# A change to a kernel

A Trainium2 kernel in raw Bass. Each change is traced through the code before it is run; then its result is given, and at the end why.

## The inputs

The reference program's inputs, by name, type and shape:

~~~text
L0_attn_x: float32 [2, 2048, 256]
L0_attn_qkv_w: float32 [768, 256]
L0_attn_qkv_b: float32 [768]
L0_attn_out_w: float32 [256, 256]
L0_attn_out_b: float32 [256]
L0_ffn_router_w0: float32 [256, 32]
L0_ffn_wg0: float32 [32, 256, 128]
L0_ffn_wu0: float32 [32, 256, 128]
L0_ffn_wd0: float32 [32, 128, 256]
L0_ffn_router_w1: float32 [256, 32]
L0_ffn_wg1: float32 [32, 256, 128]
L0_ffn_wu1: float32 [32, 256, 128]
L0_ffn_wd1: float32 [32, 128, 256]
L1_attn_Wq: float32 [256, 256]
L1_attn_Wk: float32 [256, 256]
L1_attn_Wv: float32 [256, 256]
L1_attn_Wb: float32 [256, 16]
L1_attn_Wg: float32 [256, 16]
L1_attn_Wo: float32 [256, 256]
L1_attn_bo: float32 [256]
L1_attn_ln1_g: float32 [256]
L1_attn_ln1_b: float32 [256]
L1_attn_ln2_g: float32 [256]
L1_attn_ln2_b: float32 [256]
L1_attn_w1: float32 [256, 1024]
L1_attn_b1: float32 [1024]
L1_attn_w2: float32 [1024, 256]
L1_attn_b2: float32 [256]
L1_ffn_norm_g: float32 [256]
L1_ffn_norm_b: float32 [256]
L1_ffn_slot_g: float32 [256]
L1_ffn_slot_b: float32 [256]
L1_ffn_scale: float32 [1]
L1_ffn_slot_embeds: float32 [16, 64, 256]
L1_ffn_Wg: float32 [16, 256, 512]
L1_ffn_bg: float32 [16, 512]
L1_ffn_Wu: float32 [16, 256, 512]
L1_ffn_bu: float32 [16, 512]
L1_ffn_Wd: float32 [16, 512, 256]
L1_ffn_bd: float32 [16, 256]
~~~

## The kernel

This version passes the check below. Parts that the changes do not touch are left out, as marked.

~~~python
from contextlib import ExitStack
import numpy as np
import concourse.bass as bass
from concourse import mybir
F32 = mybir.dt.float32
BF16 = mybir.dt.bfloat16
I32 = mybir.dt.int32
U32 = mybir.dt.uint32
ALU = mybir.AluOpType
ACT = mybir.ActivationFunctionType
X = mybir.AxisListType.X
P = 128
D = 256
KD = D // P
B = 2
S = 2048
T = B * S
NT = T // P
ST = S // P
H = 16
# ... lines 21 to 27 left out
    def at(self, t, j=None):
        return t * self.per + (self.ahead * self.per + (self.per if j is None else j))
    def before(self, t, back=None):
# ... lines 31 to 33 left out
    def __init__(self, sems, per=1, soft=False):
        self.sems, self.per, self.primed, self.ring = sems, per, 0 if soft else 32, len(sems)
# ... lines 36 to 38 left out
    def at(self, t, p):
        step = 32 // self.ring
        return t * (step * self.per) + (self.primed + 32 - step * p) * self.per
# ... lines 42 to 50 left out
def staged(eng, n, *stages, first=0, unroll=2, alone=None):
    lag = len(stages) - 1 if alone is None else alone
    def peeled(r):
        for s, stage in enumerate(stages):
            if 0 <= r - s < n:
                stage(first + r - s, (r - s) % unroll)
    passes = (n - lag) // unroll
    for r in range(lag):
        peeled(r)
    with eng.Fori(0, passes) as i:
        for r in range(lag, lag + unroll):
            for s, stage in enumerate(stages):
                stage(i * unroll + (first + r - s), (r - s) % unroll)
    for r in range(lag + unroll * passes, n + len(stages) - 1):
        peeled(r)
class Semaphores:
# ... lines 67 to 72 left out
    def take(self, name, soft=False):
        if soft:
            return self.lasting.enter_context(self.nc.semaphore(name))
# ... lines 76 to 85 left out
class Phase:
    def __init__(self, nc, name, sems):
        self.nc, self.name, self.sems, self.ctx = nc, name, sems, ExitStack()
# ... lines 89 to 93 left out
    def sb(self, name, shape, dt=F32):
        return self.ctx.enter_context(self.nc.sbuf_tensor(f"{self.name}_{name}", shape, dt))
    def ps(self, name, shape, dt=F32):
        return self.ctx.enter_context(self.nc.psum_tensor(f"{self.name}_{name}", shape, dt))
    def sem(self, name, soft=False):
        return self.sems.take(f"{self.name}_{name}", soft)
    def steps(self, name, per=1, ahead=2):
        return Steps(self.sem(name), per, ahead)
    def transfers(self, name, per=1, soft=False, ring=2):
        return Transfers([self.sem(f"{name}{p}", soft) for p in range(ring)], per, soft)
# ... lines 104 to 117 left out
GT = 4
GP = GT * P
# ... lines 120 to 122 left out
def layer_norm(v, t, steps, roots, src, dst, stats, mv, veps, rstd, gate, twice=False):
# ... lines 124 to 146 left out
def phase_qkv(nc, sems, x, qkv_w, qkv_b, rope, qk_sb, v_sb, ident):
# ... lines 148 to 151 left out
    N = NT // GT
    PAIRS = 3
    BN = 2 * GT + 1
    with Phase(nc, "qkv", sems) as ph:
# ... lines 156 to 172 left out
        ps_t = [ph.ps(f"ps_t{k}", [P, GP]) for k in range(KD)]
# ... lines 174 to 183 left out
        turned = ph.sem("turned")
# ... lines 185 to 191 left out
        def _(sp):
            def load(t):
# ... lines 194 to 297 left out
        def _(pe):
# ... lines 299 to 306 left out
            def turn(t):
# ... lines 308 to 358 left out
def phase_attention(nc, sems, qk_sb, v_sb, out_sb, ident, ident_bf, zeros, slots_x, slots_y, zeroed):
# ... lines 360 to 371 left out
    RING = 2
    SCALE = float(HD) ** -0.5
    KINDS = 4
# ... lines 375 to 383 left out
    with Phase(nc, "att", sems) as ph:
# ... lines 385 to 387 left out
        k_t = ph.sb("k_t", [P, 2, S], BF16)
# ... lines 389 to 408 left out
        turned = ph.steps("turned", KINDS)
# ... lines 410 to 799 left out
G = 2
GE = G * E
TOPK = 2
# ... lines 803 to 805 left out
def phase_route(nc, sems, x, o_sb, out_w, out_b, routers, x1_sb, xn_sb, lg_sb, top_val, top_idx, ident,
                w_gu, first_experts, w_landed):
    N = NT // GT
    with Phase(nc, "route", sems) as ph:
# ... lines 810 to 850 left out
        def _(sp):
# ... lines 852 to 856 left out
            def load(t, p):
# ... lines 858 to 914 left out
        def _(act):
# ... lines 916 to 930 left out
            def keep_x(t, p):
# ... lines 932 to 936 left out
                nc.scalar.copy(flat(x1_sb[:, bass.ds(t * GT, GT), :]), flat(x1[:, p, :, :])).then_inc(kept_xn.sem, 1)
                nc.scalar.copy(flat(xn_sb[:, bass.ds(t * GT, GT), :]), flat(xn[:, p, :, :])).then_inc(kept_xn.sem, 1)
# ... lines 939 to 971 left out
def phase_slots(nc, sems, lg_sb, top_val, top_idx, weight, pos, tile_expert, xn_sb, slots_x, scattered):
    TE = SLOT_TILES + 1
    with Phase(nc, "slots", sems) as ph:
# ... lines 975 to 979 left out
        before = ph.sb("before", [P, NT + 1, GE], BF16)
# ... lines 981 to 1070 left out
            did(v.tensor_copy(pos[:, :, :, :], pos_f[:, :, :, :]), "pos")
# ... lines 1072 to 1112 left out
        def _(pool):
# ... lines 1114 to 1117 left out
            pool.memset(ones[:, :], 1.0).then_inc(made, 1)
            pool.memset(tri[:, :], 1.0).then_inc(made, 1)
            pool.wait_ge(made, 4)
            pool.affine_select(out=tri[:, :], in_=tri[:, :], compare_op=ALU.is_gt, fill=0.0, base=0,
                               pattern=[[1, P]], channel_multiplier=-1).then_inc(made, 1)
            pool.nop().then_inc(made, 1)
            pool.wait_ge(step, n["pos"])
            scatter_tokens(pool, 0, 0, SCATTERS_EARLY, xn_sb, pos, slots_x, scattered[0])
# ... lines 1126 to 1135 stand in the diff
    for n in range(rows // (2 * P)):
        sp.dma_start(view[n], zeros[:, 0:2 * D]).then_inc(zeroed, 16)
    for g in range(G):
        end = (g + 1) * (SLOTS + P)
        sp.dma_start(slots_y[end - P:end, :], zeros[:, 0:D]).then_inc(zeroed, 16)
ZEROINGS = G * (SLOTS + P) // (2 * P) + G
def load_gate_up(sp, w_gu, wg, wu, landed):
    for k in range(KD):
        for i, w in enumerate((wg, wu)):
            sp.dma_start(w_gu[:, k, :, i, :], w[:, k * P:(k + 1) * P, :].rearrange("e p h -> p e h")).then_inc(landed, 16)
# ... lines 1146 to 1149 left out
def phase_experts(nc, sems, g, w_gu, w_d, next_w_d, weights, next_down, w_landed, down_landed, xn_sb, pos, scattered,
                  slots_x, slots_y, tile_expert, x1_sb, weight, ident):
    N = SLOT_TILES
    base = g * (SLOTS + P)
    with Phase(nc, f"experts{g}", sems) as ph:
# ... lines 1155 to 1160 left out
        ps_t = [ph.ps(f"ps_t{i}", [P, 512]) for i in range(2)]
# ... lines 1162 to 1172 left out
        turned = ph.steps("turned", ahead=2 * GT)
# ... lines 1174 to 1181 left out
        stored = ph.transfers("stored")
        block = ph.block()
        @block.sync
        def _(sp):
# ... lines 1186 to 1190 left out
            def load_chunk(c):
                own = slice(c * CHUNK, (c + 1) * CHUNK)
                for k in range(KD):
                    for i, w in enumerate((wg, wu)):
                        sp.dma_start(w_gu[:, k, own, i, :],
                                     w[own, k * P:(k + 1) * P, :].rearrange("e p h -> p e h")).then_inc(chunk_landed[c], 16)
            sp.wait_ge(scattered[g], 16 * SCATTERS)
            def load(t, p):
                sp.wait_ge(turned.sem, turned.at(t * GT - GT - 1))
                hold(sp, gate)
                sp.dma_start(xs[:, p * GT:(p + 1) * GT, :],
                             slots_x[bass.ds(t * GP + base, GP), :].rearrange("(n q) c -> q n c", q=P)).then_inc(x_landed.sems[p], 32)
                if g and isinstance(t, int):
                    for c in CHUNKS_BEHIND.get(t, ()):
                        load_chunk(c)
            def store(t, p):
                sp.wait_ge(y_ready.sem, y_ready.at(t * GT + GT - 1))
                hold(sp, gate)
                sp.dma_start(slots_y[bass.ds(t * GP + base, GP), :].rearrange("(n q) c -> q n c", q=P),
                             y[:, p * GT:(p + 1) * GT, :]).then_inc(stored.sems[p], 32)
            def idle(t, p):
                pass
            staged(sp, N // GT, load, idle, store, alone=2 + len(CHUNKS_BEHIND) // 2 * 2 if g else None)
            for t in (N // GT - 2, N // GT - 1):
                sp.wait_ge(stored.sems[t % 2], stored.at(t, t % 2))
        @block.gpsimd
        def _(pool):
            if g == 0:
                scatter_tokens(pool, 0, SCATTERS_EARLY, SCATTERS, xn_sb, pos, slots_x, scattered[0])
                pool.wait_ge(h_t_ready.sem, h_t_ready.at(LOOPS_RUNNING))
                scatter_tokens(pool, 1, 0, SCATTERS, xn_sb, pos, slots_x, scattered[1])
                pool.wait_ge(scattered[1], 16 * SCATTERS)
                pool.dma_start(next_w_d[:, :, :], next_down.rearrange("e h d -> h e d")).then_inc(down_landed[1], 16)
                return
            def fetch(i):
                t, k = divmod(i, TOPK)
                if i >= BACKS:
                    pool.wait_ge(back_added, i - BACKS + 1)
                pool.indirect_dma_start(out=back[:, i % BACKS, :], out_offset=None, in_=slots_y[0:SLOTS + P, :],
                                        in_offset=bass.IndirectOffsetOnAxis(ap=pos[:, t, 0, k:k + 1], axis=0)
                                        ).then_inc(back_landed[i % BACKS], 16)
            def add(i):
                t, k = divmod(i, TOPK)
                pool.wait_ge(back_landed[i % BACKS], 16 * (i // BACKS + 1))
                pool.tensor_scalar(back[:, i % BACKS, :], back[:, i % BACKS, :], weight[:, t, 0, k:k + 1], None,
# ... lines 1236 to 1239 left out
                pool.tensor_tensor(x1_sb[:, t, :], back[:, i % BACKS, :], x1_sb[:, t, :], ALU.add).then_inc(back_added, 1)
# ... lines 1241 to 1245 left out
            pool.wait_ge(back_added, SCATTERS)
        @block.tensor
        def _(pe):
# ... lines 1249 to 1255 left out
            def turn_x(t, p):
# ... lines 1257 to 1259 left out
                mm.then_inc(turned.sem, 1)
# ... lines 1261 to 1281 left out
        def _(act):
            for s in (x_ready, silu, y_ready):
                s.prime(act)
            def keep_x(t, p):
                act.wait_ge(turned.sem, turned.at(t))
                nc.scalar.copy(x_t[:, p % 2, :, :].rearrange("q k n -> q (k n)"), ps_t[p % 2][:, 0:D]).then_inc(x_ready.sem, 1)
# ... lines 1288 to 1290 left out
            def idle(t, p):
# ... lines 1292 to 1297 left out
            staged(act, N, keep_x, activate, idle, keep_y, unroll=2 * GT)
        @block.vector
        def _(v):
            for s in (h_ready, h_t_ready):
                s.prime(v)
            def multiply(t, p):
                v.wait_ge(silu.sem, silu.at(t))
                v.tensor_tensor(h[:, p % 2, :], gs[:, p % 2, :], ps_g[p % 2][:, HID:2 * HID], ALU.mult).then_inc(h_ready.sem, 1)
            def keep_h(t, p):
                v.wait_ge(h_turned.sem, h_turned.at(t))
# ... lines 1308 to 1314 stand in the diff
    with Phase(nc, "comb", sems) as ph:
        w_in = ph.sb("w_in", [P, KD, PW])
        w_s = ph.sb("w_s", [P, KD, PW])
# ... lines 1318 to 1320 left out
        bias = ph.sb("bias", [P, PW])
# ... lines 1322 to 1326 left out
        stats = ph.sb("stats", [P, GT, 6])
        mv = ph.sb("mv", [P, GT, 2])
        veps = ph.sb("veps", [P, 2, GT])
# ... lines 1330 to 1336 stand in the diff
        length = ph.sb("length", [P, GT * H])
        inv_len = ph.sb("inv_len", [P, GT * H])
        ps_t = [ph.ps(f"ps_t{k}", [P, GP]) for k in range(KD)]
# ... lines 1340 to 1346 left out
        y_landed = ph.transfers("y_landed", GT * NY, soft=True)
# ... lines 1348 to 1353 left out
        turned = ph.steps("turned", KD)
# ... lines 1355 to 1361 left out
        stored = ph.transfers("stored")
        block = ph.block()
        @block.sync
        def _(sp):
            stored.prime(sp)
            for i, w in enumerate(w_qkv):
                sp.dma_start(w_in[:, :, i * D:(i + 1) * D], w.rearrange("(k p) c -> p k c", p=P)).then_inc(consts_in, 16)
            for i, w in enumerate(w_bg):
                sp.dma_start(w_in[:, :, 3 * D + i * H:3 * D + (i + 1) * H], w.rearrange("(k p) c -> p k c", p=P)).then_inc(consts_in, 16)
            with nc.allow_non_contiguous_dma("two short columns"):
                sp.dma_start(g_col[:, :], ln_g.rearrange("(k p) -> p k", p=P)).then_inc(consts_in, 16)
                sp.dma_start(b_col[:, :], ln_b.rearrange("(k p) -> p k", p=P)).then_inc(consts_in, 16)
            def store(t, p):
                sp.wait_ge(k_done.sem, k_done.at(t))
                hold(sp, gate)
                sp.wait_ge(sigmoid.sem, sigmoid.at(t))
# ... lines 1378 to 1385 stand in the diff
            pool.memset(neg_half[:, :, :], -0.5).then_inc(set_up, 1)
            pool.wait_ge(set_up, 1)
            def fetch(t):
                p = t % 2
                pool.wait_ge(added.sem, added.before(t))
                for iy in range(GT * NY):
                    i, y = divmod(iy, NY)
                    pool.indirect_dma_start(
                        out=y_in[:, p, i, y, :], out_offset=None, in_=slots_y,
                        in_offset=bass.IndirectOffsetOnAxis(ap=pos[:, t * GT + i, G - 1, y:y + 1], axis=0)
# ... lines 1396 to 1406 left out
        def _(v):
# ... lines 1408 to 1446 left out
            def add_bias(t, p, tiles):
                for i in tiles:
                    v.wait_ge(projected.sem, projected.at(t, i + 1))
                    v.tensor_tensor(pr[:, p, i, :], ps_p[(t + i) % 3][:, 0:PW], bias[:, :], ALU.add).then_inc(proj_kept.sem, 1)
# ... lines 1451 to 1470 left out
            for t in range(N + 2):
# ... lines 1472 to 1481 left out
                if t < N:
                    v.wait_ge(roots.sem, roots.at(t))
                    v.wait_ge(turned.sem, turned.before(t))
# ... lines 1485 to 1491 left out
        def _(pe):
# ... lines 1493 to 1500 left out
            def turn_and_project(t, p):
                pe.wait_ge(norm_h.sem, norm_h.at(t))
                pe.wait_ge(h_ready.sem, h_ready.before(t, 1))
                for k in range(KD):
                    for i in range(GT):
                        mm = pe.transpose(ps_t[k][:, i * P:(i + 1) * P], hn[:, p, i, k * P:(k + 1) * P], ident[:, :])
                    mm.then_inc(turned.sem, 1)
# ... lines 1508 to 1518 left out
        def _(act):
            for s in (weights_at, kept, h_ready, root_k, sigmoid, squared):
                s.prime(act)
            def fetch(t):
                act.wait_ge(added.sem, added.before(t))
                hold(act, gate)
                nc.scalar.copy(w_c[:, t % 2, :].rearrange("q (n k) -> q n k", k=NY), weight[:, t * GT:(t + 1) * GT, G - 1, :]).then_inc(weights_at.sem, 1)
            def keep_x(t, p):
                act.wait_ge(added.sem, added.at(t))
                hold(act, gate)
                nc.scalar.copy(flat(x1_sb[:, t * GT:(t + 1) * GT, :]), flat(x2[:, p, :, :])).then_inc(kept.sem, 1)
            def keep_h(t, p):
                act.wait_ge(projected.sem, projected.before(t, 1))
                for k in range(KD):
                    act.wait_ge(turned.sem, turned.at(t, k + 1))
                    nc.scalar.copy(h_t[:, k, :], ps_t[k][:, :]).then_inc(h_ready.sem, 1)
                act.wait_ge(norm_z.sem, norm_z.at(t))
                hold(act, gate)
                nc.scalar.copy(flat(z_sb[:, t * GT:(t + 1) * GT, :]), flat(z[:, p, :, :])).then_inc(kept.sem, 1)
            def square(t, p):
                act.wait_ge(proj_kept.sem, proj_kept.at(t))
                act.wait_ge(k_done.sem, k_done.at(t - 1, 1))
                nc.scalar.activation(sq[:, :, :], pr[:, p, :, D:2 * D], ACT.Square).then_inc(squared.sem, 1)
                nc.scalar.activation(pr[:, p, :, 3 * D:PW], pr[:, p, :, 3 * D:PW], ACT.Sigmoid).then_inc(sigmoid.sem, 1)
# ... lines 1543 to 1546 left out
            for t in range(N + 2):
# ... lines 1548 to 1550 left out
                    fetch(t + 1)
                if t < N:
                    keep_x(t, t % 2)
                if t >= 2:
# ... lines 1555 to 1567 stand in the diff
        qk_in = ph.sb("qk_in", [P, 2, 2 * D])
        k_t = ph.sb("k_t", [P, 2, KD, P])
        rhs = ph.sb("rhs", [P, 2, 2 * KD, HC, 2, 32])
        tmp = ph.sb("tmp", [P, 2, 2, 8, CL])
        out = ph.sb("out", [P, 2, 2, 2, 8, CL])
        bg = ph.sb("bg", [P, B, CL, 2 * H])
        beta = ph.sb("beta", [P, 2, HR, CL])
        g = ph.sb("g", [P, 2, HR, CL])
        gam = ph.sb("gam", [P, HR, CL])
        fac = ph.sb("fac", [P, B, CL, 2, H])
        ps_t = [ph.ps(f"ps_t{i}", [P, 2 * KD, P]) for i in range(2)]
        ps_g = [ph.ps(f"ps_g{i}", [P, 2, GP]) for i in range(2)]
        gate = ph.sem("gate")
        set_up = ph.sem("set_up")
        landed = ph.transfers("landed")
        turned = ph.steps("turned")
        kept = ph.steps("kept", 3)
        grams = ph.steps("grams", 2)
        halved = ph.steps("halved", 2)
        selected = ph.steps("selected", 4)
        stored = ph.transfers("stored")
        bg_in = ph.sem("bg_in")
        cleared = ph.sem("cleared")
# ... lines 1591 to 1595 left out
        block = ph.block()
        def idle(t, p):
            pass
        @block.sync
# ... lines 1600 to 1611 stand in the diff
                sp.dma_start(gram[bass.ds(t * P, P), :], out[:, p].rearrange("q a b x i -> q (a b x i)")).then_inc(stored.sems[p], 32)
            staged(sp, NT, load, idle, store)
            for b in range(B):
                sp.wait_ge(facs.sem, facs.at(2 * b + 1))
                sp.dma_start(factors[b * S:(b + 1) * S].rearrange("(n t) a h -> n (t a h)", t=CL),
                             fac[:, b].rearrange("q t a h -> q (t a h)")).then_inc(fac_out, 16)
            for t in (NT - 2, NT - 1):
                sp.wait_ge(stored.sems[t % 2], stored.at(t, t % 2))
            sp.wait_ge(fac_out, 16 * B)
        @block.gpsimd
        def _(pool):
            for s in (gates, decays, decayed, facs):
                s.prime(pool)
            pool.memset(decay[:, :, :, :, :], 0.0).then_inc(cleared, 1)
            pool.memset(gains[:, :, :, :, :], 0.0).then_inc(cleared, 1)
            pool.wait_ge(cleared, 2)
            for t in range(CL):
                pool.memset(decay[:, :, t, :, t], 1.0).then_inc(cleared, 1)
                pool.memset(gains[:, :, t, :, t], 1.0).then_inc(cleared, 1)
            pool.wait_ge(bg_in, 16 * B)
            pool.wait_ge(cleared, 2 + 2 * CL)
            for r in range(2 * B):
                b, p = divmod(r, 2)
                pool.wait_ge(decayed.sem, decayed.before(r))
                for i in range(2):
                    own = slice(4 * i, 4 * i + 4)
                    pool.tensor_copy(g[:, p, own, :].rearrange("q (f e) t -> q f e t", f=2),
                                     by_head(bg[:, b, :, H:2 * H], p, i)).then_inc(gates.sem, 1)
                    pool.tensor_copy(beta[:, p, own, :].rearrange("q (f e) t -> q f e t", f=2),
                                     by_head(bg[:, b, :, 0:H], p, i)).then_inc(gates.sem, 1)
# ... lines 1642 to 1657 left out
                for i in range(2):
# ... lines 1659 to 1661 left out
                    pool.tensor_copy(by_head(fac[:, b, :, 1, :], p, i),
                                     decay[:, r, :, own, CL - 1].rearrange("q t (f e) -> q f e t", f=2)).then_inc(facs.sem, 1)
            pool.wait_ge(facs.sem, facs.at(2 * B - 1))
        @block.tensor
        def _(pe):
            for s in (turned, grams):
                s.prime(pe)
            def turn(t, p):
                pe.wait_ge(landed.sems[p], landed.at(t, p))
                pe.wait_ge(kept.sem, kept.before(t))
                for x in range(2 * KD):
                    mm = pe.transpose(ps_t[p][:, x, :], qk_in[:, p, x * P:(x + 1) * P], ident[:, :])
                mm.then_inc(turned.sem, 1)
            def multiply(t, p):
                pe.wait_ge(kept.sem, kept.at(t))
                for pair in range(2):
                    pe.wait_ge(selected.sem, selected.at(t - 1, 2 * pair + 2))
                    hold(pe, gate)
                    for a in range(2):
                        for half in range(KD):
                            cols = slice((a * KD + half) * 64, (a * KD + half + 1) * 64)
                            for i in range(2):
                                r = 32 * (2 * pair + i)
                                for c in range(HC):
                                    mm = pe.matmul(ps_g[pair][32 * c:32 * c + 32, i, cols],
                                                   k_t[r:r + 32, p, half, 32 * c:32 * c + 32],
                                                   rhs[r:r + 32, p, (1 - a) * KD + half, c, :, :].rearrange("q e i -> q (e i)"),
                                                   start=True, stop=True, skip_group_check=True)
                    mm.then_inc(grams.sem, 1)
            staged(pe, NT, turn, multiply)
        @block.scalar
        def _(act):
            kept.prime(act)
            act.wait_ge(set_up, 3)
            def keep(t, p):
                act.wait_ge(turned.sem, turned.at(t))
                act.wait_ge(grams.sem, grams.before(t))
                nc.scalar.copy(k_t[:, p, :, :], ps_t[p][:, KD:2 * KD, :]).then_inc(kept.sem, 1)
                for e in range(2):
                    nc.scalar.activation(rhs[:, p, :, :, e, :].rearrange("q x c i -> q x c i"),
                                         ps_t[p][:, :, :].rearrange("q x (c i) -> q x c i", i=32),
                                         ACT.Copy, scale=halves[:, e:e + 1]).then_inc(kept.sem, 1)
            staged(act, NT, keep)
        @block.vector
        def _(v):
# ... lines 1707 to 1710 left out
            for e in range(2):
                v.tensor_reduce(halves[:, e:e + 1], by_block[:, e:CPT:2], X, ALU.add).then_inc(set_up, 1)
            v.wait_ge(set_up, 3)
            def select(t, p):
                v.wait_ge(stored.sems[p], stored.before(t, p))
                for pair in range(2):
                    got = ps_g[pair][:, :, 0:256].rearrange("q r (x i) -> q r x i", i=32)
                    v.wait_ge(grams.sem, grams.at(t, pair + 1))
                    v.tensor_scalar(tmp[:, pair], got[:, :, :, 0:CL], halves[:, 0:1], None, ALU.mult).then_inc(halved.sem, 1)
                    v.wait_ge(halved.sem, halved.at(t, pair + 1))
                    for i in range(2):
                        v.scalar_tensor_tensor(out[:, p, pair, i], got[:, i, :, CL:2 * CL], halves[:, 1:2], tmp[:, pair, i],
                                               ALU.mult, ALU.add).then_inc(selected.sem, 1)
# ... lines 1724 to 1733 stand in the diff
        landed = ph.transfers("landed")
        sums = ph.steps("sums", 2)
        t_ts = ph.steps("t_ts", CL - 1 + 2 * (CL - 2))
        stored = ph.transfers("stored", 2)
        block = ph.block()
        def rows(x, r):
            return x[r // 2 * S:(r // 2 + 1) * S]
        @block.sync
        def _(sp):
            for s in (landed, stored):
                s.prime(sp)
            def load(r):
                p = r % 2
                sp.wait_ge(sums.sem, sums.before(r))
                sp.dma_start(g_in[:, p].rearrange("q t r a x -> q t (r a x)"),
                             rows(gram, r).rearrange("(n t) c -> n t c", t=CL)[:, :, p * 2 * LW:(p + 1) * 2 * LW]).then_inc(landed.sems[p], 32)
            def store(r):
# ... lines 1751 to 1753 left out
                sp.dma_start(dst[:, :, 1, p, :], decay[:, r].rearrange("q j h t -> q j (h t)")).then_inc(stored.sems[p], 32)
# ... lines 1755 to 1764 left out
        def _(v):
# ... lines 1766 to 1772 left out
            for r in range(ROUNDS):
                p = r % 2
                v.wait_ge(landed.sems[p], landed.at(r, p))
                v.wait_ge(stored.sems[p], stored.before(r, p))
                for a, scale in ((0, gains), (1, decay)):
                    two = scale[:, r].rearrange("q j (r h) t -> q j r (h t)", r=2)
                    v.tensor_tensor(two, g_in[:, p, :, :, a, :], two, ALU.mult).then_inc(sums.sem, 1)
# ... lines 1780 to 1793 left out
def phase_mix(nc, sems, proj, t_p, factors, halves, w_q, gam_col, u_o, k_end, ident):
    LOADS = 4
    HALF = H // 2
    with Phase(nc, "mix", sems) as ph:
        pr = ph.sb("pr", [P, LOADS, PW])
# ... lines 1799 to 1811 left out
        ps_t = [ph.ps(f"ps_t{i}", [P, GP]) for i in range(2)]
# ... lines 1813 to 1818 left out
        landed = ph.transfers("landed", 3, ring=LOADS)
# ... lines 1820 to 1828 left out
        turned = ph.steps("turned")
        w_q_kept = ph.steps("w_q_kept", KD)
        stored = ph.transfers("stored", 2, ring=LOADS)
        block = ph.block()
        def idle(t, p):
# ... lines 1834 to 1838 left out
        def _(sp):
            for s in (landed, stored):
                s.prime(sp)
            with nc.allow_non_contiguous_dma("the decay at each chunk's end"):
                sp.dma_start(ends[:, :, :], factors.rearrange("(i n t) a h -> n i t a h", i=B, t=CL)[:, :, CL - 1, 0, :]).then_inc(ends_in, 16)
            def load(t, p):
# ... lines 1845 to 1852 left out
                sp.dma_start(pr[:, p, :], proj[bass.ds(t * P, P), :]).then_inc(landed.sems[p], 32)
                sp.dma_start(tp_in[:, p].rearrange("q x t -> q (x t)"),
                             t_p[bass.ds(t * P, P)].rearrange("n a r x -> n (a r x)")).then_inc(landed.sems[p], 32)
                sp.dma_start(fac_in[:, p].rearrange("q a h -> q (a h)"),
                             factors[bass.ds(t * P, P)].rearrange("n a h -> n (a h)")).then_inc(landed.sems[p], 32)
            def store(t, p):
# ... lines 1859 to 1868 left out
            for t in range(NT - LOADS, NT):
                sp.wait_ge(stored.sems[t % LOADS], stored.at(t, t % LOADS))
        @block.gpsimd
        def _(pool):
# ... lines 1873 to 1880 left out
            def scale_kv(t, p):
                beta = pr[:, p, 3 * D:3 * D + H]
                pool.wait_ge(landed.sems[p], landed.at(t, p))
# ... lines 1884 to 1899 left out
        def _(pe):
# ... lines 1901 to 1930 left out
            def turn(t, p):
# ... lines 1932 to 1937 left out
                mm.then_inc(turned.sem, 1)
            staged(pe, NT, first, second, turn)
        @block.scalar
        def _(act):
            for s in (wide_t, wide_p, x_kept, w_q_kept):
                s.prime(act)
            def widen(p, places, done):
                for e in range(2):
                    nc.scalar.activation(wide[:, p % 2, places, e, :], tp_in[:, p, places, :], ACT.Copy, scale=halves[:, e:e + 1]).then_inc(done.sem, 1)
            def widen_t(t, p):
                act.wait_ge(landed.sems[p], landed.at(t, p))
                act.wait_ge(firsts.sem, firsts.before(t))
                widen(p, slice(0, H), wide_t)
            def keep_x(t, p):
# ... lines 1952 to 1955 left out
                act.wait_ge(turned.sem, turned.before(t))
                for a in range(2):
                    nc.scalar.copy(nat[:, p % 2, a, :, :], ps_x[p % 2].rearrange("q (h a d) -> q h a d", a=2, d=HD)[:, :, a, :]).then_inc(x_kept.sem, 1)
            def keep_w_q(t, p):
                act.wait_ge(turned.sem, turned.at(t))
                hold(act, gate)
                for half in range(KD):
                    nc.scalar.copy(w_q[:, half, bass.ds(t * CPT, CPT), :, :],
                                   ps_t[p % 2][:, half * 2 * P:(half + 1) * 2 * P].rearrange("q (a n t) -> q n a t", a=2, t=CL)).then_inc(w_q_kept.sem, 1)
# ... lines 1965 to 1970 left out
        def _(v):
# ... lines 1972 to 1977 left out
            def keep_y(t, p):
# ... lines 1979 to 1981 left out
                v.wait_ge(turned.sem, turned.before(t))
# ... lines 1983 to 1986 left out
def phase_chain(nc, sems, w_q, gam_col, halves, u_o, k_end, o_dram, ident, load_next):
    N = NCB // CB
    SETS = B * KD
    with Phase(nc, "chain", sems) as ph:
# ... lines 1991 to 2010 left out
        stored = ph.transfers("stored", SETS)
        block = ph.block()
        def idle(t, p):
            pass
        @block.sync
        def _(sp):
# ... lines 2017 to 2019 left out
            def load(t, p):
# ... lines 2021 to 2023 left out
                for s in range(SETS):
                    b, half = divmod(s, KD)
                    sp.dma_start(k_in[32 * s:32 * s + CL, p, :, :],
                                 k_end.rearrange("(n t) x -> n t x", t=CL)[bass.ds(t * CB + b * NCB, CB)][:, :, half * P:(half + 1) * P].rearrange("n t x -> t n x")).then_inc(k_landed.sems[p], 32)
            def store(t, p):
# ... lines 2029 to 2031 left out
                for s in range(SETS):
                    b, half = divmod(s, KD)
# ... lines 2034 to 2039 left out
        def _(act):
            u_landed.prime(act)
            def load(t, p):
# ... lines 2043 to 2045 left out
                for s in range(SETS):
                    b, half = divmod(s, KD)
                    rows = u_o.rearrange("(n t) a x -> n t a x", t=CL)[bass.ds(t * CB + b * NCB, CB)]
                    for a in range(2):
                        act.dma_start(u_in[32 * s + CL * a:32 * s + CL * (a + 1), p, :, :],
                                      rows[:, :, a, half * P:(half + 1) * P].rearrange("n t x -> t n x")).then_inc(u_landed.sems[p], 32)
            staged(act, N, load)
        @block.gpsimd
        def _(pool):
# ... lines 2055 to 2058 left out
            def fetch(t, p):
# ... lines 2060 to 2062 left out
                for s in range(SETS):
                    b, half = divmod(s, KD)
# ... lines 2065 to 2142 left out
def phase_mlp(nc, sems, o_dram, x_sb, z_sb, dense, consts_in, w2, ident):
    N = NT // GT
    wo_sb, w1_sb, g_col, b_col, b1_col, rows = dense
    with Phase(nc, "mlp", sems) as ph:
# ... lines 2147 to 2192 left out
        def _(sp):
            o_landed.prime(sp)
            def load(t, p):
# ... lines 2196 to 2257 left out
        def _(act):
# ... lines 2259 to 2266 left out
            def idle(t, p):
# ... lines 2268 to 2284 left out
        def _(v):
# ... lines 2286 to 2292 left out
            def idle(t, p):
# ... lines 2294 to 2314 left out
        def _(pool):
# ... lines 2316 to 2323 left out
            def idle(t, p):
# ... lines 2325 to 2349 left out
    N = NT // GT
# ... lines 2351 to 2458 left out
def phase_slot_stats(nc, sems, xf_t, se_t, neg_max, inv_sum, logits_t, ident):
    TB = S // GP
    with Phase(nc, "sstat", sems) as ph:
# ... lines 2462 to 2480 left out
        stored = ph.transfers("stored", TB)
        block = ph.block()
        def idle(t, p, b):
# ... lines 2484 to 2488 left out
        def _(sp):
            stored.prime(sp)
            def store(t, p, b):
# ... lines 2492 to 2498 left out
        def _(pe):
            for s in (logits, spread):
                s.prime(pe)
            def multiply(t, p, b):
# ... lines 2503 to 2509 left out
            def turn(t, p, b):
# ... lines 2511 to 2570 left out
def phase_dispatch(nc, sems, xf_sb, logit, logits_t, neg_max, inv_sum, slots, token_neg_max, token_inv_sum, ident):
    NB = NS // GP
    with Phase(nc, "disp", sems) as ph:
# ... lines 2574 to 2581 left out
        landed = [ph.sem(f"landed{p}") for p in range(2)]
# ... lines 2583 to 2594 left out
        def idle(t, p, b):
            pass
        @block.sync
        def _(sp):
            for n in range(NT // GT):
                if n >= 2:
                    sp.wait_ge(logits.sem, logits.at((n - 1) * GT - 1))
                sp.dma_start(logit[:, n % 2, :, :], logits_t[n].rearrange("j q c -> q j c")).then_inc(landed[n % 2], 16)
        @block.tensor
        def _(pe):
            for s in (logits, added):
                s.prime(pe)
            def turn(t):
                n, i = divmod(t, GT)
                pe.wait_ge(landed[n % 2], 16 * (n // 2 + 1))
# ... lines 2610 to 2668 left out
RING = 4
def load_soft_expert(sp, t, p, buffers, weights, landed):
    for dst, src in zip(buffers, weights):
        sp.dma_start(dst[:, p], src[bass.ds(t, 1), :, :].rearrange("a (k p) c -> p (a k) c", p=P)).then_inc(landed.sems[p], 32)
def load_logits(sp, t, logit, logits_t, logits_in):
    sp.dma_start(logit[:, t % 2, :, :], logits_t[t].rearrange("j q c -> q j c")).then_inc(logits_in.sems[t % 2], 32)
def phase_soft_experts(nc, sems, slots, bias_cols, buffers, weights, landed, bd, slots_out, logit, logits_t, logits_in):
    wg_sb, wu_sb, wd_sb = buffers
    with Phase(nc, "sexp", sems) as ph:
# ... lines 2678 to 2694 left out
        def _(sp):
            def load(t, p):
# ... lines 2697 to 2714 left out
        def _(pe):
            for s in (up, down):
                s.prime(pe)
            def gate_up(t, p):
                pe.wait_ge(landed.sems[p], landed.at(t, p))
# ... lines 2720 to 2749 left out
        def _(v):
# ... lines 2751 to 2753 left out
            def multiply(t, p):
# ... lines 2755 to 2770 left out
def phase_soft_combine(nc, sems, x_sb, logit, logits_t, logits_in, slots_out, token_neg_max, token_inv_sum, out, ident):
    N = NT // GT
    JG = 2
    JP = JT // JG
    with Phase(nc, "scomb", sems) as ph:
# ... lines 2776 to 2791 left out
        stored = ph.transfers("stored")
        block = ph.block()
        def idle(t, p, b):
# ... lines 2795 to 2819 left out
        def _(pe):
            for s in (spread, mixed):
                s.prime(pe)
            def turn(t, p, b):
# ... lines 2824 to 2856 left out
        def _(v):
# ... lines 2858 to 2865 left out
            def finish(t, p, b):
                v.wait_ge(stored.sems[p], stored.before(t, p))
                v.wait_ge(inv_kept.sem, inv_kept.at(t))
                for i in range(GT):
                    v.wait_ge(mixed.sem, mixed.at(t, i + 1))
                    hold(v, gate)
                    v.scalar_tensor_tensor(res[:, p, i, :], ps_o[i % 2][:, 0:D], inv[:, p, i:i + 1],
                                           flat(x_sb[:, bass.ds(t * GT + i, 1), :]), ALU.mult, ALU.add).then_inc(summed.sem, 1)
            per_sequence(v, shift, finish)
def two_layers(nc, t, out):
    scratch = {}
    for name, shape in (("slots_x", [G * (SLOTS + P), D]), ("slots_y", [G * (SLOTS + P), D]), ("proj", [T, PW]),
                        ("gram", [T, 2 * H * CL]), ("t_p", [T, 2, 2, LW]), ("factors", [T, 2, H]),
                        ("u_o", [T, 2, D]), ("k_end", [T, D]), ("delta_out", [T, D]), ("logits_t", [NT // GT, JT, P, GP])):
        scratch[name] = nc.dram_tensor(name, shape, F32, kind="Internal").ap()
    slots_x, slots_y, proj, gram, t_p, factors, u_o, k_end, delta_out, logits_t = scratch.values()
    x = t["L0_attn_x"].rearrange("b s d -> (b s) d")
    soft = {name[7:]: ap for name, ap in t.items() if name.startswith("L1_ffn_")}
    def attn1(*names):
        return [t["L1_attn_" + n] for n in names]
    with ExitStack() as sems, ExitStack() as whole:
        def held(ctx, name, shape, dt=F32):
            return ctx.enter_context(nc.sbuf_tensor(name, shape, dt))
        set_up, zeroed = [sems.enter_context(nc.semaphore(n)) for n in ("set_up", "zeroed")]
        scattered = [sems.enter_context(nc.semaphore(f"scattered{g}")) for g in range(G)]
        w_landed = sems.enter_context(nc.semaphore("w_landed"))
        down_landed = [sems.enter_context(nc.semaphore(f"down_landed{g}")) for g in range(G)]
        ident = held(whole, "ident", [P, P])
        ident_bf = held(whole, "ident_bf", [P, P], BF16)
        layer = sems.enter_context(Semaphores(nc, sems))
        with Phase(nc, "id", layer) as ph:
            identity(nc, ph, ident)
        z_sb = held(whole, "z_sb", [P, NT, D])
        with ExitStack() as ctx:
            qk_sb = held(ctx, "qk_sb", [P, NT, 2 * D])
            v_sb = held(ctx, "v_sb", [P, NT, D])
            zeros = held(ctx, "zeros", [P, 2 * D])
            phase_qkv(nc, layer, x, t["L0_attn_qkv_w"], t["L0_attn_qkv_b"], t["rope"], qk_sb, v_sb, ident)
# ... lines 2904 to 2910 left out
        x_sb = held(whole, "x_sb", [P, NT, D])
        weight = held(whole, "weight", [P, NT, G, TOPK])
        pos = held(whole, "pos", [P, NT, G, TOPK], U32)
        tile_expert = held(whole, "tile_expert", [1, G, SLOT_TILES + 1], U32)
        with ExitStack() as ctx:
            w_gu = held(ctx, "w_gu", [P, KD, E, 2, HID])
            experts = [[t[f"L0_ffn_{n}{g}"] for n in ("wg", "wu", "wd")] for g in range(G)]
            with ExitStack() as routed:
                lg_sb = held(routed, "lg_sb", [P, NT, GE])
                top_val = held(routed, "top_val", [P, NT, G, TOPK])
                top_idx = held(routed, "top_idx", [P, NT, G, TOPK])
                phase_route(nc, layer, x, z_sb, t["L0_attn_out_w"], t["L0_attn_out_b"],
                            [t[f"L0_ffn_router_w{g}"] for g in range(G)], x_sb, z_sb, lg_sb, top_val, top_idx, ident,
                            w_gu, experts[0], w_landed)
                phase_slots(nc, layer, lg_sb, top_val, top_idx, weight, pos, tile_expert, z_sb, slots_x, scattered)
            w_d = [held(ctx, "w_d", [P, E, D]), z_sb]
# ... lines 2927 to 2942 stand in the diff
            def load_next(pool):
                load_dense(nc, pool, dense, dense_in, *attn1("Wo", "bo", "ln2_g", "ln2_b", "w1", "b1", "b2"),
                           soft["norm_g"], soft["norm_b"])
            with ExitStack() as ctx:
                w_q = held(ctx, "w_q", [P, KD, NC, 2, CL])
                gam_col = held(ctx, "gam_col", [P, KD, NC])
                phase_mix(nc, layer, proj, t_p, factors, halves, w_q, gam_col, u_o, k_end, ident)
                layer.clear()
                dense_in = layer.take("dense_in")
                phase_chain(nc, layer, w_q, gam_col, halves, u_o, k_end, delta_out, ident, load_next)
# ... lines 2953 to 2959 left out
        with ExitStack() as ctx:
# ... lines 2961 to 2963 left out
            landed = Transfers([layer.take(f"soft_landed{p}") for p in range(RING)], 3, soft=True)
# ... lines 2965 to 2991 left out
~~~

## The check

Each version is built for the chip and then run in the instruction-level simulator with its race detector on. The run must end, and the outputs must be finite and agree with the reference within bounds. A version can fail by a data race, a semaphore race, a deadlock, NaN or inf, wrong values, a read of memory that it has not written, or a refusal by the build. The simulator fills memory that was never written with NaN and refuses most reads of bytes that still belong to an earlier tile.

## Change 1, to the kernel above

~~~diff
--- before.py
+++ after.py
@@ -1126,10 +1126,13 @@
 def scatter_tokens(pool, g, first, last, xn_sb, pos, slots_x, scattered):
     for i in range(first, last):
         t, r = divmod(i, TOPK)
+        if g and i >= SCATTERS_OPEN:
+            pool.wait_ge(scattered, 16 * (i - SCATTERS_OPEN + 1))
         pool.indirect_dma_start(out=slots_x, out_offset=bass.IndirectOffsetOnAxis(ap=pos[:, t, g, r:r + 1], axis=0),
                                 in_=xn_sb[:, t, :], in_offset=None).then_inc(scattered, 16)
 SCATTERS = NT * TOPK
 SCATTERS_EARLY = 14
+SCATTERS_OPEN = 3
 def zero_slots(nc, sp, zeros, slots_x, slots_y, zeroed):
     rows = slots_x.shape[0]
     view = slots_x.rearrange("(n p r) c -> n p (r c)", p=P, r=2)
@@ -1308,7 +1311,7 @@
                 v.tensor_copy(h_t[:, p % 2, :], ps_h[p % 2][:, 0:P]).then_inc(h_t_ready.sem, 1)
             staged(v, N, multiply, keep_h, unroll=2 * GT)
 PW = 3 * D + 2 * H
-def phase_combine(nc, sems, x1_sb, z_sb, weight, pos, slots_y, w_qkv, w_bg, ln_g, ln_b, proj, ident):
+def phase_combine(nc, sems, x1_sb, z_sb, weight, pos, slots_y, w_qkv, w_bg, ln_g, ln_b, proj, pr, ident):
     HALVES = ((0, 512), (512, PW))
     N = NT // GT
     NY = TOPK
@@ -1330,7 +1333,6 @@
         rstd = ph.sb("rstd", [P, 2, GT])
         neg_half = ph.sb("neg_half", [P, 2, GT])
         h_t = ph.sb("h_t", [P, KD, GP])
-        pr = ph.sb("pr", [P, 2, GT, PW])
         sq = ph.sb("sq", [P, GT, D])
         norm2 = ph.sb("norm2", [P, GT * H])
         root0 = ph.sb("root0", [P, GT * H])
@@ -1378,8 +1380,6 @@
                 hold(sp, gate)
                 sp.dma_start(proj[bass.ds(t * GP, GP), :].rearrange("(n q) c -> q n c", q=P), pr[:, p, :, :]).then_inc(stored.sems[p], 32)
             staged(sp, N, store)
-            for t in (N - 2, N - 1):
-                sp.wait_ge(stored.sems[t % 2], stored.at(t, t % 2))
         @block.gpsimd
         def _(pool):
             roots.prime(pool)
@@ -1555,13 +1555,14 @@
                     take_root(t - 2)
                 if 1 <= t <= N:
                     square(t - 1, (t - 1) % 2)
+    return stored
 CL = 16
 NC = T // CL
 NCB = S // CL
 HR = H // 2
 LW = HR * CL
 CPT = P // CL
-def phase_gram(nc, sems, proj, gram, factors, decay, gains, halves, ident):
+def phase_gram(nc, sems, proj, proj_stored, gram, factors, decay, gains, halves, ident):
     HC = P // 32
     with Phase(nc, "gram", sems) as ph:
         by_block = ph.sb("by_block", [P, CPT])
@@ -1600,12 +1601,17 @@
         def _(sp):
             for s in (landed, stored):
                 s.prime(sp)
-            for b in range(B):
-                sp.dma_start(bg[:, b, :, :], proj[b * S:(b + 1) * S, 3 * D:PW].rearrange("(n t) c -> n t c", t=CL)).then_inc(bg_in, 16)
+            def load_gates():
+                for r in (NT // GT - 2, NT // GT - 1):
+                    sp.wait_ge(proj_stored.sems[r % 2], proj_stored.at(r, r % 2))
+                for b in range(B):
+                    sp.dma_start(bg[:, b, :, :], proj[b * S:(b + 1) * S, 3 * D:PW].rearrange("(n t) c -> n t c", t=CL)).then_inc(bg_in, 16)
             def load(t, p):
                 sp.wait_ge(turned.sem, turned.before(t))
                 hold(sp, gate)
                 sp.dma_start(qk_in[:, p, :], proj[bass.ds(t * P, P), 0:2 * D]).then_inc(landed.sems[p], 32)
+                if isinstance(t, int) and t == 1:
+                    load_gates()
             def store(t, p):
                 sp.wait_ge(selected.sem, selected.at(t))
                 hold(sp, gate)
@@ -1724,10 +1730,9 @@
             staged(v, NT, select)
 def by_head(x, pair, i):
     return x.rearrange("q t (f r s e) -> q t f r s e", f=2, r=2, s=2)[:, :, :, pair, i, :].rearrange("q t f e -> q f e t")
-def phase_lanes(nc, sems, gram, decay, gains, t_p):
+def phase_lanes(nc, sems, gram, g_in, decay, gains, t_p):
     ROUNDS = 2 * B
     with Phase(nc, "lanes", sems) as ph:
-        g_in = ph.sb("g_in", [P, 2, CL, 2, 2, LW // 2])
         prod = ph.sb("prod", [P, (CL // 2) * HR * (CL // 2)])
         t_t = ph.sb("t_t", [P, 2, CL, HR, CL])
         t_clear = ph.sem("t_clear")
@@ -2927,16 +2932,19 @@
             for g in range(G):
                 phase_experts(nc, layer, g, w_gu, w_d[g], w_d[1], experts[g], experts[1][2], w_landed, down_landed, z_sb, pos, scattered,
                               slots_x, slots_y, tile_expert, x_sb, weight, ident)
-        phase_combine(nc, layer, x_sb, z_sb, weight, pos, slots_y, attn1("Wq", "Wk", "Wv"), attn1("Wb", "Wg"),
-                      *attn1("ln1_g", "ln1_b"), proj, ident)
         layer.clear()
         with ExitStack() as dense_ctx:
             halves = held(dense_ctx, "halves", [P, 2])
             with ExitStack() as lanes:
+                g_in = held(lanes, "g_in", [P, 2, CL, 2, 2, LW // 2])
+                pr = g_in[:, :, :, :, :, :].rearrange("q p t r a x -> q (p t r a x)")[:, 0:2 * GT * PW].rearrange(
+                    "q (p n c) -> q p n c", p=2, n=GT)
+                proj_stored = phase_combine(nc, layer, x_sb, z_sb, weight, pos, slots_y, attn1("Wq", "Wk", "Wv"), attn1("Wb", "Wg"),
+                                            *attn1("ln1_g", "ln1_b"), proj, pr, ident)
                 decay = held(lanes, "decay", [P, 2 * B, CL, HR, CL])
                 gains = held(lanes, "gains", [P, 2 * B, CL, HR, CL])
-                phase_gram(nc, layer, proj, gram, factors, decay, gains, halves, ident)
-                phase_lanes(nc, layer, gram, decay, gains, t_p)
+                phase_gram(nc, layer, proj, proj_stored, gram, factors, decay, gains, halves, ident)
+                phase_lanes(nc, layer, gram, g_in, decay, gains, t_p)
             dense = [held(dense_ctx, "wo_sb", [P, KD, D]), held(dense_ctx, "w1_sb", [P, KD, FB, P]),
                      held(dense_ctx, "g_col", [P, KD]), held(dense_ctx, "b_col", [P, KD]), held(dense_ctx, "b1_col", [P, FB]),
                      held(dense_ctx, "rows", [P, 4, D])]
~~~

### Trace

1. The hunks in order.
- `scatter_tokens`: for g = 1 and i >= 3, a Pool wait on `scattered` before each indirect DMA. The new constant is `SCATTERS_OPEN = 3`.
- `phase_combine`: `pr` becomes an argument, and its own `pr` allocation goes.
- combine's sync block: the two final waits on `stored.sems` go, and `stored` is returned.
- `phase_gram`: takes `proj_stored`. The `bg` loads move into `load_gates`, called from `load` at t == 1 behind waits on `proj_stored`.
- `phase_lanes`: `g_in` becomes an argument.
- `two_layers`: `layer.clear()` moves ahead of combine. `g_in` is held in `lanes`, and `pr` is a view of its first bytes.

2. Sizes of the view. CL = 16, HR = 8, so LW = 128 and `g_in` holds 2·16·2·2·64 = 8192 floats per partition, 32 KiB. PW = 768 + 32 = 800, so `pr` needs 2·4·800 = 6400 floats, 25,600 bytes. The slice `[:, 0:2 * GT * PW]` fits, dim 0 remains the partition, and the later dims stay inside the row. The uses `pr[:, p, :, :]`, `pr[:, p, i, :]` and `pr[:, p, :, D:2 * D]` index a view of shape [P, 2, 4, 800]. The operands stay fp32 in SBUF, so no engine rule changes.

3. Space. Combine grows by 7,168 bytes (32,768 in place of 25,600) plus 8 for `halves`. Gram now has an extra 32 KiB live: `x_sb` and `z_sb` 64 KiB, `g_in`, `decay` and `gains` 96 KiB, and gram's printed tensors about 31 KiB (rhs 8, qk_in, out, bg and fac 4 each, the rest smaller). That is about 191 KiB plus small items, against about 208 KiB usable. It is not within 5 KiB of the limit. `w_gu` is in the earlier `ctx`, which has closed by then.

4. Do the removed combine waits leave a store open over a reader? N = 8, and the removed waits cover stores 6 and 7, rows 3072 to 4095. In gram, `staged(sp, NT, load, idle, store)` has lag 2, so r = 0 runs `load(0)` (rows 0–127) and r = 1 runs `load(1)` (rows 128–255), both with Python ints. Those rows belong to store 0. The waiting on stores 0 to 5 for slot reuse stands in left-out vector lines.
After `load(1)` comes `load_gates`. Its first wait is `at(6, 0)` = 6·16 + 64 = 160, which is 32 primed plus four stores of 32. Its second is `at(7, 1)` = 7·16 + 64 − 16 = 160, the same sum. Both are full totals on separate semaphores. The `bg` reads of all rows and every load from t = 2 follow these waits on the same sync queue. The tail peels start at r = 32, where load's index is out of range, and inside `Fori` t is not an int, so `load_gates` runs once.

5. Can `load_gates` hang? `load(1)` waits on `turned.before(1)`, which the earlier form of `load` waited on as well, and the stores it then needs were issued in combine. Pool's `pool.wait_ge(bg_in, 16 * B)` is still met after two DMAs. No cycle appears.

6. Does lanes overwrite bytes the proj store still reads? Lanes' first write to `g_in` is `sp.dma_start(g_in[:, p]...` on sync, after sync passed both 160 waits in gram. That closes the alias.

7. The moved clear. Before, it stood between combine and gram. Now `stored` must outlive combine, and no printed `layer.clear()` stands between combine and gram's waits. Experts' sync waits for its last two stores, and Pool waits for `back_added`, before the new clear position. The bodies of `clear` and of the Phase exit are left out. The pooled semaphores of combine, gram, lanes and mix, by the printed names, come to roughly a hundred or fewer against the 256 on the core, of which some are reserved.

8. Now the scatter. For g = 1 the call is `scatter_tokens(pool, 1, 0, SCATTERS, ...)`, with SCATTERS = 32·2 = 64. Trips i = 0, 1, 2 issue without a wait, so three DMAs are open, each adding 16 to the one semaphore `scattered[1]`. At i = 3 the wait is `16 * (3 - 3 + 1)` = 16. At i = 30 it is 448, with 30 scatters issued and up to 480 possible. At i = 63 it is 976, with 63 issued and up to 1008. Every value is reachable, so it cannot hang.

9. Which increments meet the wait of 16? Suppose DMA 0 is meant. The Trainium skill says of two DMAs in flight on one semaphore that a wait for the earlier one can pass early because the later one's engine completions fill the count, and it asks for one semaphore per in-flight slot. It also says that nothing orders DMAs across the 16 engines, so same-queue issue does not make a count of 16 mean DMA 0. Here DMA 0's 16, or DMA 1's 16, or 6 + 5 + 5 from all three, all satisfy the wait at i = 3. No line orders DMA 0's increments ahead of those of 1 and 2. The same holds at each later trip, where up to three remain open.

10. Is this merely the form of the passing code? Its g = 1 path waited only for `16 * SCATTERS`, the full total, which one set of increments can meet. Other printed partial waits use a semaphore per slot: `back_landed[i % BACKS]`, `stored.sems[p]`, `landed.sems[p]`. So the new wait is of a kind the printed code keeps apart.

11. Does it damage data? Each scatter reads its own `xn_sb[:, t, :]` column, and readers still wait for the total 1024 through `16 * SCATTERS`. The early wait only paces issue, so values stay right and no memory race follows. The semaphore fault stands by itself.

12. Weighing. The alias, the moved gate loads and the clear close on the printed lines. The paced scatter is a wait on a shared DMA semaphore that different increments can meet, from i = 3 on, and it comes before combine in the run. The forecast is a semaphore race there. The remaining doubt is whether the detector treats transfers of one Pool queue as finishing in order.

Verdict before the run: it fails with a semaphore race (chance of passing: 27 in 100).

### Result

The version failed with a semaphore race.

~~~text
SemaphoreRace: Pool (I-11471) waits for semaphore $103 scattered1 >= 16, which can be met by Pool (I-11462) (incremented it to 16) and also by Pool (I-11468) (incremented it to 48): on hardware the wait may pass after either.
~~~

## Trying a fix

Step 9 found it: I-11471's wait for `scattered1` >= 16 can be met by I-11462, or by I-11468, which takes it to 48. A repair must wait for the total of all scatters issued; doing so every third trip keeps three open and leaves the readers' counts alone.

~~~diff
--- before.py
+++ after.py
@@ -1127,6 +1127,6 @@
     for i in range(first, last):
         t, r = divmod(i, TOPK)
-        if g and i >= SCATTERS_OPEN:
-            pool.wait_ge(scattered, 16 * (i - SCATTERS_OPEN + 1))
+        if g and i and i % SCATTERS_OPEN == 0:
+            pool.wait_ge(scattered, 16 * i)
         pool.indirect_dma_start(out=slots_x, out_offset=bass.IndirectOffsetOnAxis(ap=pos[:, t, g, r:r + 1], axis=0),
                                 in_=xn_sb[:, t, :], in_offset=None).then_inc(scattered, 16)
~~~

At i = 3, 6 and on to 63 exactly i scatters are issued, so `16 * i` needs every increment, and later ones are ordered after the wait. The last value, 1008, is reachable, and readers still wait for 1024. At most three scatters stay open. The main risk is a fault hidden until now in the moved `layer.clear()`, the removed store waits or the left-out lines of gram; the printed arithmetic there holds. Chance of passing: 82 in 100.

The patched version passed the check.

The pass confirms that the waits for `16 * i` clear the semaphore race and that no fault hidden behind it shows; the patched version was not run on a chip. The patch cures the fault with more order than a rolling window needs: every third trip Pool lets all open scatters finish, so their overlap with the next scatter is given up there. The try says too much in "A repair must wait for the total of all scatters issued": one semaphore for each of three slots, with slot i % 3 waited for in full before scatter i, would also make each wait definite and would keep the rolling window, with the readers waiting on all three. The moved clear and the dropped store waits were not tested alone.

## Why change 1 failed

A partial count on a semaphore that several open DMAs raise does not say which has landed. The rule comes from the message; the Trainium skill's DMA page agrees. Before the change, g = 1 waited only for the total.

On a chip the wait could really pass early, but it only paces issue. The kernel before the change issued all 64 scatters unpaced, and both later waits, sync's before its loads and Pool's before the `next_w_d` load, are still for 1024. By the printed code no data is harmed; the chip was not run.

The trace in hindsight. The forecast was right, and step 9 decided it. Step 8's values recount: 16, 448 against 480, 976 against 1008.

Step 11 is false in "Each scatter reads its own `xn_sb[:, t, :]` column": `t, r = divmod(i, TOPK)` with TOPK = 2 makes scatters 0 and 1 both read t = 0. They only read, so its conclusion holds. Step 9 is too low in "up to three remain open": after its own 6 + 5 + 5 at i = 3, scatter 3 is issued while 0, 1 and 2 are all unfinished, so four can be open at i = 4. This only strengthens its conclusion.

The semaphore count in step 7 was a guess, and slot reuse in step 4 rested on left-out vector lines; the patched version, which keeps those hunks, passed. The result settles step 12's doubt for this wait: the detector does not take the increments of the open scatters of one Pool queue as landing in order when it judges the count.

To carry over. When a wait for a count is added to a stream of DMAs, list every DMA that may still raise that semaphore before the wait passes. If DMAs that are open together raise it and the count is below the total that they can bring it to, it does not say which has landed: one cure is to wait for the total of all that were issued, with later ones ordered after the wait, another is to give each open slot its own semaphore.
